# A change to a kernel

A Trainium2 kernel in raw Bass. Each change is traced through the code before it is run; then its result is given, and at the end why.

## The inputs

From the reference program:

~~~python
kernel_name = 'mk_adaln_d1_jaxref_r8_e0be88'
~~~

The reference program's inputs, by name, type and shape:

~~~text
L0_attn_x: float32 [2, 2048, 128]
L0_attn_W_in: float32 [128, 512]
L0_attn_conv_w: float32 [256, 1, 4]
L0_attn_conv_b: float32 [256]
L0_attn_W_xp: float32 [256, 40]
L0_attn_W_dt: float32 [8, 256]
L0_attn_dt_bias: float32 [256]
L0_attn_A_log: float32 [256, 16]
L0_attn_D_skip: float32 [256]
L0_attn_W_out: float32 [256, 128]
L0_ffn_Wq: float32 [128, 128]
L0_ffn_routers: float32 [255, 128]
L0_ffn_leaf_keys: float32 [256, 128]
L0_ffn_leaf_values: float32 [256, 128]
L0_ffn_Wout_w: float32 [128, 128]
L0_ffn_Wout_b: float32 [128]
L0_c: float32 [2, 128]
L0_wmod: float32 [128, 768]
~~~

## The kernel

This version passes the check below. Parts that the changes do not touch are left out, as marked.

~~~python
import math
import concourse.bass as bass
from concourse import mybir
from contextlib import ExitStack
def kernel_body(
    nc: bass.Bass,
    x: bass.AP,
    W_in: bass.AP,
    conv_w: bass.AP,
    conv_b: bass.AP,
    W_xp: bass.AP,
    W_dt: bass.AP,
    dt_bias: bass.AP,
    A_log: bass.AP,
    D_skip: bass.AP,
    W_out: bass.AP,
    Wq: bass.AP,
    routers: bass.AP,
    leaf_values: bass.AP,
    Wo: bass.AP,
    Wo_b: bass.AP,
    c: bass.AP,
    wmod: bass.AP,
    out: bass.AP,
):
    f32 = mybir.dt.float32
    bf16 = mybir.dt.bfloat16
    ALU = mybir.AluOpType
    ACT = mybir.ActivationFunctionType
    P = 128
    BATCH, L, DM = x.shape
    DI = W_out.shape[0]
    HALVES = DI // P
    R = W_dt.shape[0]
    N = (W_xp.shape[1] - R) // 2
    TAPS = conv_w.shape[2]
    HALO = TAPS - 1
    T = 512
    TILES = T // P
    CHUNKS = L // T
    GROUPS = BATCH * CHUNKS
    STEPS = N * HALVES
    K = GROUPS * STEPS
    NODES = routers.shape[0]
    LEAVES = leaf_values.shape[0]
    DEPTH = LEAVES.bit_length() - 1
    EPS = 1e-5
    THETA = 2.0 ** -5
    KNEE = -math.log(THETA)
    GATE_MIN = 0.25
    QUARTERS = 4
    NQ = N // QUARTERS
    B_HI, C_ROW, B_MID, B_LO = 0, N, 64, 96
    PAIRS = K // HALVES
    RB, RY, RD, RP, RW = 3, HALVES, 5, 4, 2
    RM = {"f": 2, "t": 1}
    AHEAD_EXP, AHEAD_FILL, AHEAD_DBU, LAG_SUM = 4, 3, 2, 5
    N_STATS, N_XHAT = 5, 7
    F_SILU, F_ABS, F_SP, F_POLY, F_DELTA, F_DU = 12, (16, 18), (19, 20, 21, 22, 23, 24), (22, 23, 24, 26), 27, (28, 29)
    F_HI, F_R1, F_MID, F_R2, F_LO = 22, 23, 25, 26, 28
    T_GATE, T_ADD, T_STATS, T_RSTD, T_XHAT = (4, 5), 15, 16, 17, 19
    U_TANH, U_SIG, U_LEAF, U_FIN = F_SILU, (13, 14), (15, 16, 17, 18, 19, 20), 31
    JOBS = {
        "f": {("xp", 0): (1, (1, 2, 3, 4)), ("xp", 1): (1, (5, 6, 7, 8)), ("z", 0): (1, (9,)), ("z", 1): (1, (10,)),
              ("dt", 0): (1, (14, 15)), ("dt", 1): (1, (16, 17)), ("xd", 0): (1, (18, 19)), ("tr", 0): (2, (28,))},
        "t": {("node", 0): (-2, (1,)), ("node", 1): (-2, (4,)), ("yt", 0): (-1, (7,)), ("yt", 1): (-1, (10,)),
              ("out", 0): (-1, (12, 13)), ("tr", 0): (-1, (21,)), ("pt", 0): (-2, (23,)), ("pt", 1): (-2, (25,)),
              ("ff", 0): (-2, (27, 28, 29))},
    }
    BY_DVE = {"out", "ff"}
    FIRST, LAST = -2, GROUPS + 1
    job_at, read_at, reads = {}, {"f": [], "t": []}, {}
    for side in JOBS:
        for g in range(FIRST, LAST + 1):
            for (name, part), (off, _) in JOBS[side].items():
                if 0 <= g + off < GROUPS:
                    job_at[side, name, part, g + off] = len(read_at[side])
                    by = "dve" if name in BY_DVE else "act"
                    reads[side, by] = reads.get((side, by), 0) + 1
                    read_at[side].append((side, by, reads[side, by]))
    ctx = ExitStack()
    with ctx:
        def sb(name, shape, dt=f32):
            return ctx.enter_context(nc.sbuf_tensor(name, shape, dt))
        def sem(name):
            return ctx.enter_context(nc.semaphore(name))
        ident = sb("ident", [P, P])
        sel = sb("sel", [P, N, P], bf16)
        ones = sb("ones", [P, P])
        half_col = sb("half_col", [P, 1])
        third_col = sb("third_col", [P, 1])
        knee_col = sb("knee_col", [P, 1])
        neg_knee_col = sb("neg_knee_col", [P, 1])
        knee_ln = sb("knee_ln", [P, 1])
        w_in = sb("w_in", [P, 2 * DI])
        w_xp = sb("w_xp", [P, HALVES, P])
        w_dt = sb("w_dt", [R, DI])
        dtb = sb("dtb", [P, HALVES])
        w_xdt = sb("w_xdt", [P, HALVES, DI])
        w_out = sb("w_out", [P, HALVES, DM])
        wq = sb("wq", [P, DM])
        wo_b = sb("wo_b", [1, DM])
        w_conv = sb("w_conv", [P, TAPS, DI])
        zeros = sb("zeros", [P, HALO])
        cbias = sb("cbias", [P, HALVES])
        dskip = sb("dskip", [P, HALVES])
        alog = sb("alog", [P, HALVES, N])
        a_neg = sb("a_neg", [P, HALVES, N])
        c_col = sb("c_col", [P, BATCH])
        c_silu = sb("c_silu", [P, BATCH])
        c_wide = sb("c_wide", [P, BATCH, P])
        mod_col = sb("mod_col", [P, 6, BATCH])
        rout_t = sb("rout_t", [P, 2 * P])
        leafv_t = sb("leafv_t", [P, 2 * P])
        wo_t = sb("wo_t", [P, DM])
        w_node = sb("w_node", [P, 2 * P])
        leaf_out = sb("leaf_out", [P, 2, DM])
        w_out_g = sb("w_out_g", [P, BATCH, HALVES, DM])
        leaf_out_g = sb("leaf_out_g", [P, BATCH, 2, DM])
        wo_b_g = sb("wo_b_g", [1, BATCH, DM])
        diag_d = sb("diag_d", [P, HALVES, P])
        xs = sb("xs", [P, GROUPS * TILES, DM])
        dA = sb("dA", [P, RD, T])
        dbu = sb("dbu", [P, RW, HALVES, T])
        h = sb("h", [P, RP, HALVES, T])
        state = sb("state", [P, N, HALVES])
        c_rows = sb("c_rows", [P, QUARTERS, NQ, T])
        zu = sb("zu", [P, 2, 2 * HALVES, T])
        delta = sb("delta", [P, 2, HALVES, T])
        du = sb("du", [P, 2, HALVES, T])
        b_parts = sb("b_parts", [P, 2, T], bf16)
        f_bn = sb("f_bn", [P, TILES, 6])
        f_mv = sb("f_mv", [P, TILES, 2])
        f_ve = sb("f_ve", [P, TILES])
        f_rs = sb("f_rs", [P, TILES])
        f_xhat = sb("f_xhat", [P, TILES, DM])
        f_hT = sb("f_hT", [P, HALO + T])
        xd = sb("xd", [P, T])
        b_rest = sb("b_rest", [P, T])
        sp_abs = sb("sp_abs", [P, HALVES, T])
        sp_e = sb("sp_e", [P, HALVES, T])
        sp_t = sb("sp_t", [P, HALVES, T])
        sp_ln = sb("sp_ln", [P, HALVES, T])
        yg = sb("yg", [P, HALVES, T])
        ygT = sb("ygT", [P, HALVES, T])
        t_bn = sb("t_bn", [P, TILES, 6])
        t_mv = sb("t_mv", [P, TILES, 2])
        t_ve = sb("t_ve", [P, TILES])
        t_rs = sb("t_rs", [P, TILES])
        t_xhat = sb("t_xhat", [P, TILES, DM])
        t_hT = sb("t_hT", [P, T])
        go_r = sb("go_r", [P, TILES, LEAVES])
        go_l = sb("go_l", [P, TILES, LEAVES])
        prob = [sb("prob_even", [P, TILES, LEAVES // 2]), sb("prob_odd", [P, TILES, LEAVES])]
        probT = sb("probT", [P, 2, T])
        taps = ygT[:, :, :].rearrange("p a (b k) -> p (a b) k", k=TAPS)
        rout = yg[:, 0, 0:2 * DM].rearrange("p (i d) -> p i d", i=2)
        leafv = yg[:, 0, 2 * DM:4 * DM].rearrange("p (i d) -> p i d", i=2)
        wo = yg[:, 1, 0:DM]
        w_dtin = yg[:, 1, DM:DM + HALVES * R].rearrange("p (h r) -> p h r", h=HALVES)
        w_dtin_t = t_xhat[0:R, 0:HALVES, :].rearrange("r h e -> r (h e)")
        w_mod = probT[:, :, :].rearrange("p a t -> p (a t)")[:, 0:6 * DM].rearrange("p (j d) -> p j d", j=6)
        gate_raw = prob[0][:, :, :].rearrange("p i n -> p (i n)").rearrange("p (b i d) -> p b i d", b=BATCH, i=2)
        gate_sgn = prob[1][:, 0:BATCH, :].rearrange("p b (i d) -> p b i d", i=2)
        gate_abs = prob[1][:, BATCH:2 * BATCH, :].rearrange("p b (i d) -> p b i d", i=2)
        bb = [ctx.enter_context(nc.psum_tensor(f"bb{i}", [P, T], f32)) for i in range(RB)]
        yb = [ctx.enter_context(nc.psum_tensor(f"yb{i}", [P, T], f32)) for i in range(RY)]
        mb = {side: [ctx.enter_context(nc.psum_tensor(f"m{side}{i}", [P, T], f32)) for i in range(RM[side])]
              for side in RM}
        c_dram = nc.dram_tensor("c_dram", [GROUPS, N, T], f32, kind="Internal").ap()
        s_w = sem("weights_loaded")
        s_x0 = sem("x_of_group_0_loaded")
        s_x = sem("x_of_other_groups_loaded")
        s_rt = sem("rout_zeroed")
        s_wz = sem("w_xp_zeroed")
        s_const = sem("constants_made")
        s_pool = sem("pool_seq")
        s_dseq = sem("dve_seq")
        s_aseq = sem("act_seq")
        s_pre_pe = sem("pre_products")
        s_pre_cp = sem("pre_copied")
        s_csilu = sem("c_silu_ready")
        s_cwide = sem("c_wide_ready")
        s_aexp = sem("a_exp_ready")
        s_aneg = sem("a_neg_ready")
        s_wready = sem("scaled_weights_ready")
        s_fill = sem("b_filled")
        s_dbu = sem("dbu_done")
# ... lines 189 to 209 left out
        s_hi = sem("b_hi_ready")
# ... lines 211 to 228 left out
        block = ctx.enter_context(nc.Block())
        def job(side, name, part, g):
            n = job_at[side, name, part, g]
            return n, mb[side][n % RM[side]]
        def read_step(side, name, part):
            return JOBS[side][name, part][1][-1] + 1
        def wait_job(eng, side, name, part, g):
            eng.wait_ge(s_job[side], job_at[side, name, part, g] + 1)
        def wait_read(eng, side, name, part, g):
            _, by, count = read_at[side][job_at[side, name, part, g]]
            eng.wait_ge(s_read[side, by], count)
        def wait_bank(eng, side, n):
            if n >= RM[side]:
                _, by, count = read_at[side][n - RM[side]]
                eng.wait_ge(s_read[side, by], count)
        def saves(pair):
            g, n = divmod(pair, N)
            return (g // CHUNKS) * (CHUNKS - 1) * N + (g % CHUNKS) * N + (n if saved(pair) else 0)
        def saved(pair):
            return pair // N % CHUNKS < CHUNKS - 1
        n_front, n_rest = 12, 9
        @block.sync
        def _(sp):
            count = {s_wfront: 0, s_w: 0}
            def load(dst, src, which=s_w):
                count[which] += 1
                sp.dma_start(dst, src, allow_slow_non_contiguous=True).then_inc(which, 16)
            def load_x(g):
                b, ch = divmod(g, CHUNKS)
                sp.dma_start(xs[:, g * TILES:(g + 1) * TILES, :],
                             x[b, ch * T:(ch + 1) * T, :].rearrange("(i p) d -> p i d", p=P)).then_inc(s_x if g else s_x0, 16)
# ... lines 260 to 286 left out
            for g in range(-1, LAST + 1):
                f, u = g + 1, g - 2
                if f < GROUPS:
                    wait_read(sp, "f", "xd", 0, f)
                    sp.dma_start(c_dram[f, :, :], xd[C_ROW:C_ROW + N, :]).then_inc(s_cst, 16)
                    sp.wait_ge(s_cst, 16 * (f + 1))
                    for q in range(QUARTERS):
# ... lines 294 to 298 left out
                if u >= 0:
                    b, ch = divmod(u, CHUNKS)
                    wait_read(sp, "t", "ff", 0, u)
                    sp.dma_start(out[b, ch * T:(ch + 1) * T, :].rearrange("(i p) d -> p i d", p=P),
                                 xs[:, u * TILES:(u + 1) * TILES, :]).then_inc(s_out, 16)
            sp.wait_ge(s_out, 16 * GROUPS)
        @block.gpsimd
        def _(pool):
            seq = 0
            def chain(ins):
                nonlocal seq
                seq += 1
                ins.then_inc(s_pool, 1)
                pool.wait_ge(s_pool, seq)
# ... lines 313 to 329 left out
            def leaf_products(level, side):
                n = 1 << level
                dst = prob[level % 2][:, :, 0:2 * n].rearrange("p i (n two) -> p i n two", two=2)[:, :, :, side]
                node = (go_l, go_r)[side][:, :, n - 1:2 * n - 1]
                if level == 0:
                    return nc.gpsimd.tensor_copy(dst, node)
                return nc.gpsimd.tensor_tensor(dst, prob[(level + 1) % 2][:, :, 0:n], node, ALU.mult)
            for g in range(-1, LAST + 1):
                f, u = g + 1, g - 2
                front, leaf = f < GROUPS, 0 <= u < GROUPS
                for s in range(STEPS):
                    if 0 <= g < GROUPS and s % HALVES == HALVES - 1:
# ... lines 342 to 349 left out
                        nc.gpsimd.tensor_tensor(hp, hp, c_rows[:, q, n % NQ, :].unsqueeze(1).broadcast_to([P, HALVES, T]),
                                                ALU.mult).then_inc(s_hc, 1)
                    if front and s == F_R1:
                        pool.wait_ge(s_hi, f + 1)
                        nc.gpsimd.tensor_tensor(b_rest[:, :], xd[:, :], b_parts[:, f % 2, :],
                                                ALU.subtract).then_inc(s_r1, 1)
                    if front and s == F_R2:
                        pool.wait_ge(s_r1, f + 1)
                        pool.wait_ge(s_mid, f + 1)
                        nc.gpsimd.tensor_tensor(b_rest[:, :], b_rest[:, :], b_parts[:, f % 2, :],
                                                ALU.subtract).then_inc(s_r2, 1)
                    if front and s in F_DU:
                        half = F_DU.index(s)
                        pool.wait_ge(s_delta, HALVES * f + half + 1)
                        pool.wait_ge(s_silu, f + 1)
                        nc.gpsimd.tensor_tensor(du[:, f % 2, half, :], delta[:, f % 2, half, :],
                                                zu[:, f % 2, HALVES + half, :], ALU.mult).then_inc(s_du, 1)
                    if leaf and s in U_LEAF:
                        at = U_LEAF.index(s)
                        if at == 0:
                            pool.wait_ge(s_sig, u + 1)
                            for level in range(DEPTH - 4):
                                chain(leaf_products(level, 0))
                                chain(leaf_products(level, 1))
                        elif at < 4:
                            chain(leaf_products(DEPTH - 5 + at, 0))
                            chain(leaf_products(DEPTH - 5 + at, 1))
                        elif at == 4:
                            if u:
                                wait_job(pool, "t", "pt", 1, u - 1)
                            leaf_products(DEPTH - 1, 0).then_inc(s_leafL, 1)
                        else:
                            leaf_products(DEPTH - 1, 1).then_inc(s_prob, 1)
        @block.scalar
        def _(act):
            seq = 0
            def chain(ins):
                nonlocal seq
                seq += 1
                ins.then_inc(s_aseq, 1)
                act.wait_ge(s_aseq, seq)
            def rstd(var, out_, done, done_sem):
                act.wait_ge(var, done)
                chain(nc.scalar.activation(out_[0][:, :], out_[1][:, :], ACT.Ln))
                nc.scalar.activation(out_[0][:, :], out_[0][:, :], ACT.Exp, scale=-0.5).then_inc(done_sem, 1)
            act.wait_ge(s_wfront, 16 * n_front)
            act.wait_ge(s_const, 1)
            nc.scalar.activation(c_silu[:, :], c_col[:, :], ACT.Silu).then_inc(s_csilu, 1)
            nc.scalar.preload_act_table_set("natural_log_exp_and_others")
            chain(nc.scalar.activation(knee_ln[:, :], zeros[:, 0:1], ACT.Exp, bias=neg_knee_col[:, :]))
            chain(nc.scalar.activation(knee_ln[:, :], knee_ln[:, :], ACT.Ln, bias=ones[:, 0:1]))
            act.wait_ge(s_w, 16 * n_rest)
            nc.scalar.activation(a_neg[:, :, :], alog[:, :, :], ACT.Exp).then_inc(s_aexp, 1)
            def softplus_parts(f, at):
                if at:
                    act.wait_ge(s_aseq, seq)
                if at == 0:
                    return nc.scalar.activation(sp_t[:, :, :], sp_abs[:, :, :], ACT.Relu,
                                                bias=neg_knee_col[:, :]), s_aseq
                if at == 1:
                    return nc.scalar.activation(sp_e[:, :, :], sp_t[:, :, :], ACT.Exp, scale=-1.0,
                                                bias=neg_knee_col[:, :]), s_aseq
                if at == 2:
                    return nc.scalar.activation(sp_t[:, :, :], sp_e[:, :, :], ACT.Identity, scale=-0.25,
                                                bias=third_col[:, :]), s_poly
                if at == 3:
                    return nc.scalar.activation(sp_abs[:, :, :], sp_abs[:, :, :], ACT.Relu, scale=-1.0,
                                                bias=knee_col[:, :]), s_aseq
                if at == 4:
                    return nc.scalar.activation(sp_abs[:, :, :], sp_abs[:, :, :], ACT.Exp,
                                                bias=neg_knee_col[:, :]), s_aseq
                return nc.scalar.activation(sp_ln[:, :, :], sp_abs[:, :, :], ACT.Ln, bias=ones[:, 0:1]), s_sp
            for g in range(FIRST, LAST + 1):
                m2, f, t, u = g + 2, g + 1, g - 1, g - 2
                norm, front, tail, leaf = m2 < GROUPS, 0 <= f < GROUPS, 0 <= t < GROUPS, 0 <= u < GROUPS
                fb, tb = f // CHUNKS, t // CHUNKS
                for s in range(STEPS):
                    k = g * STEPS + s
                    ke = k + AHEAD_EXP
                    if 0 <= ke < K:
                        ge, se = divmod(ke, STEPS)
                        n, half = divmod(se, HALVES)
                        if se < HALVES:
                            act.wait_ge(s_delta, HALVES * ge + half + 1)
                        if ke >= RD:
                            act.wait_ge(s_scan, ke - RD + 1)
                        if ke == 0:
                            act.wait_ge(s_aneg, 1)
                        nc.scalar.activation(dA[:, ke % RD, :], delta[:, ge % 2, half, :], ACT.Exp,
                                             scale=a_neg[:, half, n:n + 1]).then_inc(s_dA, 1)
                    if norm and s == N_STATS:
                        rstd(s_fvar, (f_rs, f_ve), m2 + 1, s_frs)
                    if norm and s == read_step("f", "tr", 0):
                        fb2 = m2 // CHUNKS
                        if m2:
                            wait_job(act, "f", "z", 1, m2 - 1)
                        if m2 % CHUNKS:
                            nc.scalar.activation(f_hT[:, 0:HALO], f_hT[:, T:T + HALO], ACT.Copy).then_inc(s_halo, 1)
                        else:
                            nc.scalar.activation(f_hT[:, 0:HALO], zeros[:, :], ACT.Copy).then_inc(s_halo, 1)
                        wait_job(act, "f", "tr", 0, m2)
                        if m2 == 0:
                            act.wait_ge(s_modc, 1)
                        act.wait_ge(s_halo, m2 + 1)
                        nc.scalar.activation(f_hT[:, HALO:HALO + T], job("f", "tr", 0, m2)[1][:, :], ACT.Identity,
                                             scale=mod_col[:, 1, fb2:fb2 + 1],
                                             bias=mod_col[:, 0, fb2:fb2 + 1]).then_inc(s_read["f", "act"], 1)
                    for half in range(HALVES):
                        if front and s == read_step("f", "xp", half):
                            wait_job(act, "f", "xp", half, f)
                            nc.scalar.activation(zu[:, f % 2, HALVES + half, :], job("f", "xp", half, f)[1][:, :],
                                                 ACT.Identity,
                                                 bias=cbias[:, half:half + 1]).then_inc(s_read["f", "act"], 1)
                        if front and s == read_step("f", "z", half):
                            wait_job(act, "f", "z", half, f)
                            if f >= 2:
                                act.wait_ge(s_gate, HALVES * (f - 2) + half + 1)
                            nc.scalar.activation(zu[:, f % 2, half, :], job("f", "z", half, f)[1][:, :],
                                                 ACT.Copy).then_inc(s_read["f", "act"], 1)
                    if front and s == F_SILU:
                        wait_read(act, "f", "z", 1, f)
                        nc.scalar.activation(zu[:, f % 2, :, :], zu[:, f % 2, :, :], ACT.Silu).then_inc(s_silu, 1)
                    if leaf and s == U_TANH:
                        wait_read(act, "t", "node", 1, u)
                        nc.scalar.activation(go_r[:, :, :], go_r[:, :, :], ACT.Tanh, scale=0.5).then_inc(s_tanh, 1)
                    if s == F_SILU and (front or leaf):
                        nc.scalar.preload_act_table_set("natural_log_exp_and_others")
                    if leaf and s == U_SIG[0]:
                        act.wait_ge(s_tanh, u + 1)
                        chain(nc.scalar.activation(go_l[:, :, :], go_r[:, :, :], ACT.Identity, scale=-0.5,
                                                   bias=half_col[:, :]))
                    if leaf and s == U_SIG[1]:
                        nc.scalar.activation(go_r[:, :, :], go_r[:, :, :], ACT.Identity, scale=0.5,
                                             bias=half_col[:, :]).then_inc(s_sig, 1)
                    if front and s == read_step("f", "xd", 0):
                        wait_job(act, "f", "xd", 0, f)
                        if f:
                            act.wait_ge(s_cst, 16 * f)
                            act.wait_ge(s_r1, f)
                        nc.scalar.activation(xd[:, :], job("f", "xd", 0, f)[1][:, :],
                                             ACT.Copy).then_inc(s_read["f", "act"], 1)
                    if front and s == F_HI:
                        nc.scalar.activation(b_parts[:, f % 2, :], xd[:, :], ACT.Copy).then_inc(s_hi, 1)
                    if front and s == F_MID:
                        act.wait_ge(s_r1, f + 1)
                        nc.scalar.activation(b_parts[B_MID:P, f % 2, :], b_rest[B_MID:P, :],
                                             ACT.Copy).then_inc(s_mid, 1)
                    if front and s == F_LO:
                        act.wait_ge(s_r2, f + 1)
                        nc.scalar.activation(b_parts[B_LO:P, f % 2, :], b_rest[B_LO:P, :],
                                             ACT.Copy).then_inc(s_lo, 1)
                    if front and s in F_ABS:
                        half = F_ABS.index(s)
                        wait_job(act, "f", "dt", half, f)
                        bank = job("f", "dt", half, f)[1]
                        if f:
                            act.wait_ge(s_delta, HALVES * f)
                        nc.scalar.activation(delta[:, f % 2, half, :], bank[:, :], ACT.Relu,
                                             bias=dtb[:, half:half + 1])
                        nc.scalar.activation(sp_abs[:, half, :], bank[:, :], ACT.Abs,
                                             bias=dtb[:, half:half + 1]).then_inc(s_read["f", "act"], 1)
                    if front and s in F_SP:
                        at = F_SP.index(s)
                        if at == 0:
                            wait_read(act, "f", "dt", 1, f)
                        ins, done = softplus_parts(f, at)
                        seq += done is s_aseq
                        ins.then_inc(done, 1)
                    if tail and s == T_RSTD:
                        rstd(s_tvar, (t_rs, t_ve), t + 1, s_trs)
                    for half in range(HALVES):
                        if tail and s == read_step("t", "yt", half):
                            wait_job(act, "t", "yt", half, t)
                            nc.scalar.activation(ygT[:, half, :], job("t", "yt", half, t)[1][:, :],
                                                 ACT.Copy).then_inc(s_read["t", "act"], 1)
                    if tail and s == read_step("t", "tr", 0):
                        wait_job(act, "t", "tr", 0, t)
                        nc.scalar.activation(t_hT[:, :], job("t", "tr", 0, t)[1][:, :], ACT.Identity,
                                             scale=mod_col[:, 4, tb:tb + 1],
                                             bias=mod_col[:, 3, tb:tb + 1]).then_inc(s_read["t", "act"], 1)
                    for part in range(2):
                        if leaf and s == read_step("t", "pt", part):
                            wait_job(act, "t", "pt", part, u)
                            if u and part == 0:
                                wait_job(act, "t", "ff", 0, u - 1)
                            nc.scalar.activation(probT[:, part, :], job("t", "pt", part, u)[1][:, :],
                                                 ACT.Copy).then_inc(s_read["t", "act"], 1)
                        if leaf and s == read_step("t", "node", part):
                            wait_job(act, "t", "node", part, u)
                            if u:
                                act.wait_ge(s_prob, u)
                            nc.scalar.activation(go_r[:, 2 * part:2 * part + 2, :],
                                                 job("t", "node", part, u)[1][:, :].rearrange(
                                                     "p (i n) -> p i n", n=LEAVES),
                                                 ACT.Copy).then_inc(s_read["t", "act"], 1)
        @block.tensor
        def _(pe):
            def transpose(dst, src):
                return nc.tensor.transpose(dst, src, ident[:, :])
            pe.wait_ge(s_wfront, 16 * n_front)
            pe.wait_ge(s_const, 1)
            pe.wait_ge(s_csilu, 1)
            for m in range(6):
                last = nc.tensor.matmul(yb[0][:, m * BATCH:(m + 1) * BATCH], w_mod[:, m, :], c_silu[:, :],
                                        start=True, stop=True)
            last.then_inc(s_pre_pe, 1)
            pe.wait_ge(s_cwide, 1)
            for b in range(BATCH):
                for i, m in enumerate((2, 5)):
                    last = nc.tensor.matmul(yb[1][:, (2 * b + i) * DM:(2 * b + i + 1) * DM], c_wide[:, b, :],
                                            w_mod[:, m, :], start=True, stop=True)
            last.then_inc(s_pre_pe, 1)
            for hh in range(HALVES):
                last = nc.tensor.transpose(bb[0][0:R, hh * P:(hh + 1) * P], w_dtin[:, hh, :], ident[:, :])
            last.then_inc(s_wdtt, 1)
            pe.wait_ge(s_wdtc, 1)
            for hh in range(HALVES):
                last = nc.tensor.matmul(bb[1][:, hh * DI:(hh + 1) * DI], w_dtin_t[:, hh * P:(hh + 1) * P],
                                        w_dt[:, :], start=True, stop=True)
            last.then_inc(s_wdtp, 1)
            def weight_transposes():
                pe.wait_ge(s_w, 16 * n_rest)
                pe.wait_ge(s_wdt, 1)
                for i in range(2):
                    transpose(bb[0][:, i * P:(i + 1) * P], rout[:, i, :])
                    transpose(bb[1][:, i * P:(i + 1) * P], leafv[:, i, :])
                transpose(bb[2][:, 0:P], wo).then_inc(s_pre_pe, 1)
            def weight_products():
                pe.wait_ge(s_pre_cp, 1)
                nc.tensor.matmul(mb["t"][0][:, 0:2 * P], wq[:, :], rout_t[:, :], start=True, stop=True)
                for i in range(2):
                    last = nc.tensor.matmul(mb["t"][0][:, (2 + i) * DM:(3 + i) * DM],
                                            leafv_t[:, i * P:(i + 1) * P], wo_t[:, :], start=True, stop=True)
                last.then_inc(s_pre_pe, 1)
            def product(g, side, name, part, piece, pieces):
                n, bank = job(side, name, part, g)
                b = g // CHUNKS
                if piece == 0:
                    wait_bank(pe, side, n)
                tiles = range(piece * TILES // pieces, (piece + 1) * TILES // pieces)
                if (side, name) == ("f", "tr"):
                    pe.wait_ge(s_fxh, g + 1)
                    for i in tiles:
                        last = transpose(bank[:, i * P:(i + 1) * P], f_xhat[:, i, :])
                elif name == "xp":
                    if piece == 0:
                        wait_read(pe, "f", "tr", 0, g)
                        if g == 0:
                            pe.wait_ge(s_wconv, 1)
                    last = nc.tensor.matmul(bank[:, :], w_conv[:, piece, part * P:(part + 1) * P],
                                            f_hT[:, piece:piece + T], start=piece == 0, stop=piece == TAPS - 1)
                elif name == "z":
                    wait_read(pe, "f", "tr", 0, g)
                    for i in tiles:
                        last = nc.tensor.matmul(bank[:, i * P:(i + 1) * P],
                                                f_hT[:, HALO + i * P:HALO + (i + 1) * P],
                                                w_in[:, DI + part * P:DI + (part + 1) * P], start=True, stop=True)
                elif name == "xd":
                    if piece == 0:
                        pe.wait_ge(s_silu, g + 1)
                    last = nc.tensor.matmul(bank[:, :], w_xp[:, piece, :], zu[:, g % 2, HALVES + piece, :],
                                            start=piece == 0, stop=piece == HALVES - 1)
                elif name == "dt":
                    if piece == 0:
                        pe.wait_ge(s_silu, g + 1)
                        if g == 0:
                            pe.wait_ge(s_wdt, 1)
                    last = nc.tensor.matmul(bank[:, :], w_xdt[:, piece, part * P:(part + 1) * P],
                                            zu[:, g % 2, HALVES + piece, :],
                                            start=piece == 0, stop=piece == HALVES - 1)
                elif name == "yt":
                    pe.wait_ge(s_gate, HALVES * g + part + 1)
                    for i in tiles:
                        last = transpose(bank[:, i * P:(i + 1) * P], yg[:, part, i * P:(i + 1) * P])
                elif name == "out":
                    if piece == 0:
                        wait_read(pe, "t", "yt", 1, g)
                        if g == 0:
                            pe.wait_ge(s_wready, 1)
                    for i in tiles:
                        for hh in range(HALVES):
                            last = nc.tensor.matmul(bank[:, i * P:(i + 1) * P], ygT[:, hh, i * P:(i + 1) * P],
                                                    w_out_g[:, b, hh, :], start=hh == 0, stop=hh == HALVES - 1)
                elif (side, name) == ("t", "tr"):
                    pe.wait_ge(s_txh, g + 1)
                    for i in tiles:
                        last = transpose(bank[:, i * P:(i + 1) * P], t_xhat[:, i, :])
                elif name == "node":
                    wait_read(pe, "t", "tr", 0, g)
                    for i in range(2):
                        tile = 2 * part + i
                        last = nc.tensor.matmul(bank[:, i * LEAVES:(i + 1) * LEAVES],
                                                t_hT[:, tile * P:(tile + 1) * P], w_node[:, :],
                                                start=True, stop=True)
                elif name == "pt":
                    pe.wait_ge(s_prob, g + 1)
                    pe.wait_ge(s_leafL, g + 1)
                    for i in tiles:
                        last = transpose(bank[:, i * P:(i + 1) * P],
                                         prob[(DEPTH - 1) % 2][:, i, part * P:(part + 1) * P])
                else:
                    if piece == 0:
                        wait_read(pe, "t", "pt", 1, g)
                    for i in tiles:
                        dst = bank[:, i * P:(i + 1) * P]
                        nc.tensor.matmul(dst, ones[0:1, :], wo_b_g[0:1, b, :], start=True, stop=False)
                        for hh in range(2):
                            last = nc.tensor.matmul(dst, probT[:, hh, i * P:(i + 1) * P], leaf_out_g[:, b, hh, :],
                                                    start=False, stop=hh == 1)
                if piece == pieces - 1:
                    last.then_inc(s_job[side], 1)
            for g in range(FIRST, LAST + 1):
                for s in range(STEPS):
                    k = g * STEPS + s
                    kf, ks = k + AHEAD_FILL, k - LAG_SUM
                    if 0 <= kf < K and kf % HALVES == 0:
                        pair = kf // HALVES
                        gf, n = divmod(pair, N)
                        if n == 0:
                            pe.wait_ge(s_lo, gf + 1)
                        if pair == 0:
                            pe.wait_ge(s_pre_cp, 1)
                        if pair >= RB:
                            pe.wait_ge(s_dbu, pair - RB + 1)
                        nc.tensor.matmul(bb[pair % RB][:, :], sel[:, n, :], b_parts[:, gf % 2, :],
                                         start=True, stop=True).then_inc(s_fill, 1)
                    if 0 <= ks < K:
                        gs, ss = divmod(ks, STEPS)
                        n, half = divmod(ss, HALVES)
                        hg = HALVES * gs + half
                        bank = yb[hg % RY]
                        tiles = [slice(i * P, (i + 1) * P) for i in range(TILES)]
                        if n == 0:
                            if hg >= RY:
                                pe.wait_ge(s_gate, hg - RY + 1)
                            for tile in tiles:
                                nc.tensor.matmul(bank[:, tile], zu[:, gs % 2, HALVES + half, tile],
                                                 diag_d[:, half, :], start=tile.start == 0, stop=False,
                                                 skip_group_check=True)
                        pe.wait_ge(s_hc, ks // HALVES + 1)
                        for tile in tiles:
                            last = nc.tensor.matmul(bank[:, tile], h[:, ks // HALVES % RP, half, tile], ident[:, :],
                                                    start=False, stop=n == N - 1, is_transpose=True,
                                                    skip_group_check=True)
                        last.then_inc(s_sum, 1)
                    for side in JOBS:
                        for (name, part), (off, steps) in JOBS[side].items():
                            if s in steps and 0 <= g + off < GROUPS:
                                product(g + off, side, name, part, steps.index(s), len(steps))
                    if g == -1 and s == 18:
                        weight_transposes()
                    if g == -1 and s == 20:
                        weight_products()
        @block.vector
        def _(dve):
            seq = 0
            def chain(ins):
                nonlocal seq
                seq += 1
                ins.then_inc(s_dseq, 1)
                dve.wait_ge(s_dseq, seq)
            v = nc.vector
            def stats(g, bn, mv, ve, ready):
                for i in range(TILES):
                    last = v.bn_stats(bn[:, i, :], xs[:, g * TILES + i, :])
                chain(last)
                for i in range(TILES):
                    last = v.bn_aggr(mv[:, i, :], bn[:, i, :])
                chain(last)
                v.tensor_scalar(ve[:, :], mv[:, :, 1], EPS, None, ALU.add).then_inc(ready, 1)
            def normalise(g, mv, rs, rs_ready, xhat, ready):
                dve.wait_ge(rs_ready, g + 1)
                for i in range(TILES):
                    last = v.tensor_scalar(xhat[:, i, :], xs[:, g * TILES + i, :], mv[:, i, 0:1], rs[:, i:i + 1],
                                           ALU.subtract, ALU.mult)
                last.then_inc(ready, 1)
            def front_weights():
# ... lines 727 to 731 left out
                dve.wait_ge(s_wfront, 16 * n_front)
                for tap in range(TAPS):
                    last = v.tensor_tensor(w_conv[:, tap, :], w_in[:, 0:DI], taps[:, :, tap], ALU.mult)
                last.then_inc(s_wconv, 1)
                dve.wait_ge(s_pre_pe, 1)
# ... lines 737 to 744 left out
            def gates():
                dve.wait_ge(s_pre_pe, 2)
                chain(v.tensor_copy(gate_raw[:, :, :, :],
                                    yb[1][:, :].rearrange("p (b i d) -> p b i d", b=BATCH, i=2)))
                v.tensor_scalar(gate_sgn[:, :, :, :], gate_raw[:, :, :, :], 0.0, 2.0, ALU.is_ge, ALU.mult)
                chain(v.scalar_tensor_tensor(gate_abs[:, :, :, :], gate_raw[:, :, :, :], -1.0,
                                             gate_raw[:, :, :, :], ALU.mult, ALU.max))
                chain(v.tensor_scalar(gate_abs[:, :, :, :], gate_abs[:, :, :, :], GATE_MIN, None, ALU.max))
                chain(v.scalar_tensor_tensor(gate_raw[:, :, :, :], gate_sgn[:, :, :, :], -1.0,
                                             gate_abs[:, :, :, :], ALU.add, ALU.mult))
            def scan_weights():
                dve.wait_ge(s_w, 16 * n_rest)
                for hh in range(HALVES):
                    v.tensor_scalar(diag_d[:, hh, :], ident[:, :], dskip[:, hh:hh + 1], None, ALU.mult)
                dve.wait_ge(s_aexp, 1)
                v.tensor_scalar(a_neg[:, :, :], a_neg[:, :, :], -1.0, None, ALU.mult).then_inc(s_aneg, 1)
                dve.wait_ge(s_pre_pe, 3)
                v.tensor_copy(rout_t[:, :], bb[0][:, 0:2 * P])
                v.tensor_copy(wo_t[:, :], bb[2][:, 0:P])
                v.tensor_copy(leafv_t[:, :], bb[1][:, 0:2 * P]).then_inc(s_pre_cp, 1)
            def tail_weights():
                dve.wait_ge(s_pre_pe, 4)
                v.tensor_copy(w_node[:, :], mb["t"][0][:, 0:2 * P])
                chain(v.tensor_copy(leaf_out[:, :, :],
                                    mb["t"][0][:, 2 * DM:4 * DM].rearrange("p (i d) -> p i d", d=DM)))
                for b in range(BATCH):
                    for i in range(2):
                        v.tensor_tensor(w_out_g[:, b, i, :], w_out[:, i, :], gate_raw[:, b, 0, :], ALU.mult)
                        v.tensor_tensor(leaf_out_g[:, b, i, :], leaf_out[:, i, :], gate_raw[:, b, 1, :], ALU.mult)
                    last = v.tensor_tensor(wo_b_g[0:1, b, :], wo_b[0:1, :], gate_raw[0:1, b, 1, :], ALU.mult)
                last.then_inc(s_wready, 1)
            for g in range(FIRST, LAST + 1):
                m2, f, t, u = g + 2, g + 1, g - 1, g - 2
                norm, front, tail, leaf = m2 < GROUPS, 0 <= f < GROUPS, 0 <= t < GROUPS, 0 <= u < GROUPS
                for s in range(STEPS):
# ... lines 780 to 823 left out
                    if norm and s == N_XHAT:
                        if m2:
                            wait_job(dve, "f", "tr", 0, m2 - 1)
                        normalise(m2, f_mv, f_rs, s_frs, f_xhat, s_fxh)
                    if front and s in F_POLY:
                        at = F_POLY.index(s)
                        if at == 0:
                            dve.wait_ge(s_poly, f + 1)
# ... lines 832 to 843 left out
                        poly_seq = seq
                    if front and s == F_DELTA:
                        dve.wait_ge(s_dseq, poly_seq)
                        for half in range(HALVES):
                            v.tensor_tensor(delta[:, f % 2, half, :], delta[:, f % 2, half, :], sp_ln[:, half, :],
                                            ALU.add).then_inc(s_delta, 1)
                    if tail and s in T_GATE:
                        half = T_GATE.index(s)
                        hg = HALVES * t + half
                        dve.wait_ge(s_sum, t * STEPS + STEPS - HALVES + half + 1)
                        if t:
                            wait_job(dve, "t", "yt", half, t - 1)
                        v.tensor_tensor(yg[:, half, :], yb[hg % RY][:, :], zu[:, t % 2, half, :],
                                        ALU.mult).then_inc(s_gate, 1)
                    if tail and s == T_ADD:
                        wait_job(dve, "t", "out", 0, t)
                        x1 = xs[:, t * TILES:(t + 1) * TILES, :]
                        v.tensor_tensor(x1, job("t", "out", 0, t)[1][:, :].rearrange("p (i d) -> p i d", d=DM), x1,
                                        ALU.add).then_inc(s_read["t", "dve"], 1)
                    if tail and s == T_STATS:
                        wait_read(dve, "t", "out", 0, t)
                        stats(t, t_bn, t_mv, t_ve, s_tvar)
                    if tail and s == T_XHAT:
                        if t:
                            wait_job(dve, "t", "tr", 0, t - 1)
                        normalise(t, t_mv, t_rs, s_trs, t_xhat, s_txh)
                    if leaf and s == U_FIN:
                        wait_job(dve, "t", "ff", 0, u)
                        x1 = xs[:, u * TILES:(u + 1) * TILES, :]
                        v.tensor_tensor(x1, job("t", "ff", 0, u)[1][:, :].rearrange("p (i d) -> p i d", d=DM), x1,
                                        ALU.add).then_inc(s_read["t", "dve"], 1)
_INS = ["L0_attn_x", "L0_attn_W_in", "L0_attn_conv_w", "L0_attn_conv_b", "L0_attn_W_xp", "L0_attn_W_dt",
        "L0_attn_dt_bias", "L0_attn_A_log", "L0_attn_D_skip", "L0_attn_W_out", "L0_ffn_Wq", "L0_ffn_routers",
        "L0_ffn_leaf_values", "L0_ffn_Wout_w", "L0_ffn_Wout_b", "L0_c", "L0_wmod"]
_OUTS = [((2, 2048, 128), "float32")]
def kernel(**inputs):
# ... lines 880 to 885 left out
    for name in _INS:
        a = _np.ascontiguousarray(inputs[name])
        arrays[f"in_{name}_dram"] = a
        args.append(nc.dram_tensor(f"in_{name}_dram", a.shape, _mybir.dt.from_np(a.dtype), kind="ExternalInput").ap())
    for i, (shape, dtype) in enumerate(_OUTS):
        dt = _mybir.dt.from_np(_np.dtype(dtype))
        args.append(nc.dram_tensor(f"out_{i}_dram", shape, dt, kind="ExternalOutput").ap())
    kernel_body(nc, *args)
# ... lines 894 to 897 left out
~~~

## The check

Each version is built for the chip and then run in the instruction-level simulator with its race detector on. The run must end, and the outputs must be finite and agree with the reference within bounds. A version can fail by a data race, a semaphore race, a deadlock, NaN or inf, wrong values, a read of memory that it has not written, or a refusal by the build. The simulator fills memory that was never written with NaN and refuses most reads of bytes that still belong to an earlier tile.

## Change 1, to the kernel above

~~~diff
--- before.py
+++ after.py
@@ -56,16 +56,16 @@
     RM = {"f": 2, "t": 1}
     AHEAD_EXP, AHEAD_FILL, AHEAD_DBU, LAG_SUM = 4, 3, 2, 5
     N_STATS, N_XHAT = 5, 7
-    F_SILU, F_ABS, F_SP, F_POLY, F_DELTA, F_DU = 12, (16, 18), (19, 20, 21, 22, 23, 24), (22, 23, 24, 26), 27, (28, 29)
-    F_HI, F_R1, F_MID, F_R2, F_LO = 22, 23, 25, 26, 28
-    T_GATE, T_ADD, T_STATS, T_RSTD, T_XHAT = (4, 5), 15, 16, 17, 19
-    U_TANH, U_SIG, U_LEAF, U_FIN = F_SILU, (13, 14), (15, 16, 17, 18, 19, 20), 31
+    F_SILU, F_ABS, F_SP, F_POLY, F_DELTA, F_DU = 10, (13, 15), (16, 17, 18, 19, 20, 21), (20, 21, 22, 23), 24, (25, 26)
+    F_HI, F_R1, F_MID, F_R2, F_LO = 18, 19, 21, 22, 24
+    T_GATE, T_ADD, T_STATS, T_RSTD, T_XHAT = (4, 5), 13, 14, 15, 17
+    U_TANH, U_SIG, U_LEAF, U_FIN = F_SILU, (11, 12), (13, 14, 15, 16, 17, 18), 31
     JOBS = {
-        "f": {("xp", 0): (1, (1, 2, 3, 4)), ("xp", 1): (1, (5, 6, 7, 8)), ("z", 0): (1, (9,)), ("z", 1): (1, (10,)),
-              ("dt", 0): (1, (14, 15)), ("dt", 1): (1, (16, 17)), ("xd", 0): (1, (18, 19)), ("tr", 0): (2, (28,))},
-        "t": {("node", 0): (-2, (1,)), ("node", 1): (-2, (4,)), ("yt", 0): (-1, (7,)), ("yt", 1): (-1, (10,)),
-              ("out", 0): (-1, (12, 13)), ("tr", 0): (-1, (21,)), ("pt", 0): (-2, (23,)), ("pt", 1): (-2, (25,)),
-              ("ff", 0): (-2, (27, 28, 29))},
+        "f": {("xp", 0): (1, (0, 1)), ("xp", 1): (1, (2, 3)), ("z", 0): (1, (7,)), ("z", 1): (1, (8,)),
+              ("dt", 0): (1, (11, 12)), ("dt", 1): (1, (13, 14)), ("xd", 0): (1, (15, 16)), ("tr", 0): (2, (28,))},
+        "t": {("node", 0): (-2, (0,)), ("node", 1): (-2, (3,)), ("yt", 0): (-1, (6,)), ("yt", 1): (-1, (8,)),
+              ("out", 0): (-1, (10, 11)), ("tr", 0): (-1, (19,)), ("pt", 0): (-2, (22,)), ("pt", 1): (-2, (24,)),
+              ("ff", 0): (-2, (26, 27, 28))},
     }
     BY_DVE = {"out", "ff"}
     FIRST, LAST = -2, GROUPS + 1
@@ -489,6 +489,7 @@
                         nc.scalar.activation(xd[:, :], job("f", "xd", 0, f)[1][:, :],
                                              ACT.Copy).then_inc(s_read["f", "act"], 1)
                     if front and s == F_HI:
+                        wait_read(act, "f", "xd", 0, f)
                         nc.scalar.activation(b_parts[:, f % 2, :], xd[:, :], ACT.Copy).then_inc(s_hi, 1)
                     if front and s == F_MID:
                         act.wait_ge(s_r1, f + 1)
@@ -596,8 +597,9 @@
                         wait_read(pe, "f", "tr", 0, g)
                         if g == 0:
                             pe.wait_ge(s_wconv, 1)
-                    last = nc.tensor.matmul(bank[:, :], w_conv[:, piece, part * P:(part + 1) * P],
-                                            f_hT[:, piece:piece + T], start=piece == 0, stop=piece == TAPS - 1)
+                    for tap in range(piece * TAPS // pieces, (piece + 1) * TAPS // pieces):
+                        last = nc.tensor.matmul(bank[:, :], w_conv[:, tap, part * P:(part + 1) * P],
+                                                f_hT[:, tap:tap + T], start=tap == 0, stop=tap == TAPS - 1)
                 elif name == "z":
                     wait_read(pe, "f", "tr", 0, g)
                     for i in tiles:
~~~

### Trace

1. The diff, hunk by hunk.
- Hunk 1: the step constants `F_*`, `T_ADD` to `T_XHAT`, `U_*` and the `JOBS` steps move earlier. `xp` goes from 4 pieces to 2. Banks `mb["f"][0..1]`, `mb["t"][0]`, semaphores `s_job`, `s_read`, `s_aseq`, `s_dseq` are touched. The dict order is unchanged, so `job_at` and `read_at` are unchanged.
- Hunk 2: adds `wait_read(act, "f", "xd", 0, f)` before the `F_HI` copy of `xd` into `b_parts`.
- Hunk 3: `xp` loops over taps inside a piece; reads `w_conv`, `f_hT`.

2. Hunk 3. The old code had 4 pieces indexed as taps, so TAPS = 4. With pieces = 2, piece 0 runs taps 0, 1 and piece 1 runs taps 2, 3. `start=tap == 0` and `stop=tap == TAPS - 1` bracket one group on one bank, and `last` is tap 3 at the final piece. Shapes match the old matmul.

3. New timetable (read step = last step + 1), STEPS = 32.
- Side f, PE steps / ACT read: xp0 0-1 / 2; xp1 2-3 / 4; z0 7 / 8; z1 8 / 9; dt0 11-12 / 13; dt1 13-14 / 15; xd 15-16 / 17; tr 28 / 29.
- Side t: node0 0 / 1; node1 3 / 4; yt0 6 / 7; yt1 8 / 9; out 10-11 / DVE 13; tr 19 / 20; pt0 22 / 23; pt1 24 / 25; ff 26-28 / DVE 31.
- `F_ABS` = (13, 15) agrees with the dt read steps. Issue order and read order follow the dict order on both sides, so the counted waits name the right increments.

4. Bank reuse. Side f, two banks, each job waits on the read two jobs back: z0 at 7 needs xp0 read (2); z1 at 8 needs xp1 read (4); dt0 at 11 needs 8; dt1 at 13 needs 9; xd at 15 needs 13; tr at 28 needs 15; the next xp0 waits on the tr read at 29. Side t, one bank: node0 at 0 needs the ff read at 31 of the trip before; node1 at 3 needs 1; yt0 at 6 needs 4; yt1 at 8 needs 7; out at 10 needs 9; tr at 19 needs 13; pt0 at 22 needs 20; pt1 at 24 needs 23; ff at 26 needs 25. Every producer sits at an earlier step.

5. Hunk 2. `xd` is written by ACT at 17, read by ACT at 18. The new wait is on the writer's own `s_read["f", "act"]` count, issued one step earlier, so it is met and orders the read. The old order had the Abs, SP0 wait at 19, the xd copy at 20, `F_HI` at 22, with only `s_aseq` waits between; the new line replaces that gap.

6. Does `F_HI` for group f overwrite `b_parts[:, f % 2, :]` while PE still reads it for group f-2? With g = f-1, fills of group f-2 = g-1 have kf up to g*32 - 2, issued at k = g*32 - 5, step 27 of trip g-1. At 17 ACT does `wait_job(act, "f", "xd", 0, f)`, a later matmul. The Trainium skill, PSUM — Partial Sum Buffer, states that matmuls start and complete in program order, so those fills are finished.

7. B split chain: HI 18 (`s_hi`), R1 19, MID 21 (`s_r1`), R2 22 (`s_r1`, `s_mid`), LO 24 (`s_r2`), fill of group f at step 29 (`s_lo`). R1 of f rewrites `b_rest` after LO of f-1 read it: ACT's waits between include `wait_job` on xp0 of f, which PE issues after the fill that waited `s_lo` >= f. Closed through PE.

8. Does `zu[:, f % 2, HALVES + half, :]` get rewritten too early? ACT now writes it at steps 2 and 4 of trip g, f = g+1, parity that of g-1. Among the readers for group g-1:
- PE sum: `matmul(bank[:, tile], zu[:, gs % 2, HALVES + half, tile], diag_d...)` only `if n == 0`, ks = gs*32 + 0, 1, at steps 5, 6 of trip g-1. The xp job waited on is a later matmul.
- Pool `du` at 25, 26 of trip g-2, incrementing `s_du`; its consumer is in left-out DVE lines. The gap is more than a full trip in both versions, but the old xp0 read at 5 and the new at 2 both need a chain, and one is: dA waits `s_scan` >= ke-4, scans of group g-1 that use `du` through `dbu`. Those lines are not printed.
The z halves carry `s_gate` >= 2(f-2)+half+1, raised at 4, 5; ACT waits at 8, 9.

9. `delta[:, f % 2, half, :]` is written at 13, 15. Its last dA reads for group g-1 have ke up to g*32 - 1, at step 27 of trip g-1, with `s_scan` waits after them. `s_delta` >= 2f covers DVE's reads of `sp_ln` and `delta` for f-1. New `F_DELTA` 24 precedes the dA wait at ke = f*32, step 28, and `F_DU` at 25, 26.

10. Softplus. SP0 at 16 waits on the dt1 read (15). The parts run 16 to 21; `s_poly` rises at 18, `s_sp` at 21. In the trips, `chain` users of `s_aseq`: U_SIG[0] at 11, `rstd` at 5 and 15; none lies inside 16 to 21. SP3 (19) rewrites `sp_abs` read by SP0, ordered by the `s_aseq` wait; unchanged spacing. `F_POLY` = (20, 21, 22, 23) against the old (22, 23, 24, 26): the lines of parts 0 to 3 are left out. If part 1 or 2 waited `s_sp` at DVE step 21 or 22, ACT's step 21 depends on nothing from DVE step 21: its dA waits scans one step back. DVE chains in `stats` sit at 5 and 14, before the poly window.

11. Tail: gate 4, 5, yt 6, 8; add 13, stats 14, rstd 15, xhat 17, tr 19. Does the ACT write of `ygT` at 7 follow PE's `out` of t-1? The yt job is a later matmul. `t_hT` at 20 follows the node jobs likewise. Leaf: tanh at 10 waits node1 read, sig 11, 12, pool 13 to 18, pt 22. At 10 Silu and Tanh precede the preload as before.

12. Setup trip g = -1, unmoved steps 18 and 20. `weight_transposes` at 18 waits `s_w`, `s_wdt` and writes `bb`; `weight_products` at 20 waits `s_pre_cp`. Do moved steps collide? dt for f = 0 now at 11 waits `s_wdt`; ACT's Abs at 13 follows it. The steps at which DVE calls `front_weights`, `gates`, `scan_weights`, `tail_weights` and raises `s_wdt` are left out (lines 727 to 731, 737 to 744, 780 to 823). Aliases `rout`, `wo`, `w_mod`, `gate_raw`, `taps`, `w_dtin_t` live in tail and leaf buffers first rewritten in trips 1 and 2, unaffected by a shift of a few steps. xp0 for f = 0 at step 0 waits `s_wconv`, from `front_weights`, which `s_modc` use at trip -2 step 29 places earlier only if raised there; that line is unseen.

13. Weighing. No printed wait lost its producer, no count order changed, and no space changed. The riskiest new access is the `F_HI` read of `xd` one step after its write, closed by the added `wait_read`. The residual risks are in unprinted DVE lines: a poly read of `sp_ln` or `sp_e`, and the setup steps. The forecast is a pass.

Verdict before the run: it passes the check (chance of passing: 77 in 100).

### Result

The version passed the check.

## Why change 1 passed

A near version failed with a data race:

~~~text
RaceCondition: Single-core race (core 0)
READ(xd) without proper synchronization with prior op WRITE(xd) which is Activation instruction #21, but this READ is only synchronized with Activation instructions through #20.
Prior Instruction I-988 : ACT Activation wait:S[f_product_done]>=8 out=[dt.float32@xd_set:[[512, 128], [1, 512]]] in=[dt.float32@mf1_set:[[512, 128], [1, 512]], 0, 1, 0] func=ActivationFunctionType.Copy  update:S[f_product_read_by_act]++1
Current Instruction I-991 : ACT Activation out=[dt.bfloat16@b_parts_set:[[1024, 128], [1, 512]]] in=[dt.float32@xd_set:[[512, 128], [1, 512]], 0, 1, 0] func=ActivationFunctionType.Copy  update:S[b_hi_ready]++1
~~~

From that version to this one:

~~~diff
--- before.py
+++ after.py
@@ -490,4 +490,5 @@
                                              ACT.Copy).then_inc(s_read["f", "act"], 1)
                     if front and s == F_HI:
+                        wait_read(act, "f", "xd", 0, f)
                         nc.scalar.activation(b_parts[:, f % 2, :], xd[:, :], ACT.Copy).then_inc(s_hi, 1)
                     if front and s == F_MID:
~~~

The tightest new spot is `xd` on ScalarE: the copy out of PSUM moves to step 17 and the `F_HI` read to 18. The added `wait_read(act, "f", "xd", 0, f)` waits on the writer's own `s_read["f", "act"]` increment.

The near version lacks only that line. I-988 is the write for f = 0: job 7, hence `f_product_done>=8` and bank `mf1`. I-991 is the `F_HI` copy into `b_parts` and shows no wait. It is synchronized through Activation #20, and the write is #21.

The rule comes from the message: on ScalarE, a read behind a write needs a wait or an explicit drain covering the writer. The Trainium skill, VectorE: DVE Perf Modes, measures stale reads of this kind and says the compiler also requires a semaphore. It does not measure this ScalarE copy pair, and the chip is not run.

The original kernel had both copies without that wait, at steps 20 and 22. There softplus part 1 was issued behind the write, and part 2 at step 21 ran `act.wait_ge(s_aseq, seq)` on it. Now part 2 shares step 18 with `F_HI` and stands after it in the code, so its wait comes too late.

The trace in hindsight. The forecast was right. Step 5 decided it, naming the `xd` pair and the added wait.

Step 5 is false in "with only `s_aseq` waits between": once ke reaches RD, the dA activations at steps 21 and 22 also wait on `s_scan`. It also did not identify part 2's `s_aseq` wait at step 21 as the old protection.

Step 1 overstates the move: `U_FIN` stays at 31 and the side f `tr` job stays at 28. Step 4 skipped the bank waits of xp0 (the `xd` read, 17) and xp1 (the tr read, 29); both are met.

Steps 8, 10 and 12 rested on left-out DVE lines: the `du` chain, the poly parts and scan timing, the setup steps. The pass settles those doubts for the simulator only.

To carry over. When a step schedule in raw Bass is tightened, find what ordered each unguarded same-engine write and read before, since it may be an unrelated wait that fell between them. Then check the code order inside the shared step to see whether that wait still comes before the read.
